# A change to a kernel

A Trainium2 kernel in raw Bass. Each change is traced through the code before it is run; then its result is given, and at the end why.

## The inputs

From the reference program:

~~~python
kernel_name = 'mk_prb_d2_jaxref_r4_60d1b3'
~~~

The reference program's inputs, by name, type and shape:

~~~text
L0_attn_x: float32 [2, 2048, 256]
L0_attn_W_z: float32 [256, 256]
L0_attn_W_params: float32 [96, 256]
L0_attn_conv_w: float32 [256, 1, 4]
L0_attn_W_dt: float32 [256, 64]
L0_attn_b_dt: float32 [256]
L0_attn_A_log: float32 [256, 16]
L0_attn_D: float32 [256]
L0_attn_W_out: float32 [256, 256]
L0_ffn_controller: float32 [256, 16, 4]
L0_ffn_f1: float32 [256, 16, 4, 64]
L0_ffn_f2: float32 [16, 4, 64, 256]
L0_ffn_bias: float32 [16, 4, 64]
L1_attn_fw_Win: float32 [256, 1024]
L1_attn_fw_convw: float32 [512, 4]
L1_attn_fw_convb: float32 [512]
L1_attn_fw_Wx: float32 [512, 48]
L1_attn_fw_Wdt: float32 [16, 512]
L1_attn_fw_bdt: float32 [512]
L1_attn_fw_Alog: float32 [512, 16]
L1_attn_fw_D: float32 [512]
L1_attn_fw_Wout: float32 [512, 256]
L1_attn_bw_Win: float32 [256, 1024]
L1_attn_bw_convw: float32 [512, 4]
L1_attn_bw_convb: float32 [512]
L1_attn_bw_Wx: float32 [512, 48]
L1_attn_bw_Wdt: float32 [16, 512]
L1_attn_bw_bdt: float32 [512]
L1_attn_bw_Alog: float32 [512, 16]
L1_attn_bw_D: float32 [512]
L1_attn_bw_Wout: float32 [512, 256]
L1_attn_fwn_w: float32 [256]
L1_attn_fwn_b: float32 [256]
L1_attn_fin_w: float32 [256]
L1_attn_fin_b: float32 [256]
L1_attn_ff_W1: float32 [256, 512]
L1_attn_ff_b1: float32 [512]
L1_attn_ff_W2: float32 [512, 256]
L1_attn_ff_b2: float32 [256]
L1_ffn_W_exp: float32 [256, 1024]
L1_ffn_b_exp: float32 [1024]
L1_ffn_up_weights: float32 [10, 512, 2, 2]
L1_ffn_up_bias: float32 [1024]
L1_ffn_down_weights: float32 [10, 512, 2, 2]
L1_ffn_W_con: float32 [1024, 256]
L1_ffn_b_con: float32 [256]
L1_ffn_down_bias: float32 [256]
~~~

## The kernel

This version passes the check below. Parts that the changes do not touch are left out, as marked.

~~~python
from contextlib import ExitStack
import concourse.bass as bass
from concourse import mybir
ALU = mybir.AluOpType
ACT = mybir.ActivationFunctionType
F32 = mybir.dt.float32
BF16 = mybir.dt.bfloat16
AX = mybir.AxisListType
P = 128
E = 256
C = E // P
B = 2
L = 2048
T = B * L
TT = 512
TC = 1024
NS = 16
# ... lines 18 to 22 left out
CREDIT = 2
EPS = 1e-5
ds = bass.ds
class Mem:
# ... lines 27 to 29 left out
    def sb(self, name, shape, dt=F32):
        return self.ctx.enter_context(self.nc.sbuf_tensor(f"{self.tag}_{name}", shape, dt))
    def ps(self, name, shape, dt=F32):
        return self.ctx.enter_context(self.nc.psum_tensor(f"{self.tag}_{name}", shape, dt))
    def sem(self, name):
        Mem.used.append(self.nc.alloc_semaphore(name=f"{self.tag}_{name}"))
        return Mem.used[-1]
# ... lines 37 to 40 left out
def constants(nc, k):
    with ExitStack() as ctx:
        m = Mem(nc, ctx, "const")
        zeroed, step = m.sem("zeroed"), m.sem("step")
# ... lines 45 to 51 left out
        def _(pool):
            pool.memset(k.ident[:], 0.0).then_inc(step, 1)
            pool.wait_ge(step, 1)
            pool.affine_select(out=k.ident[:], in_=k.ident[:], compare_op=ALU.not_equal, fill=1.0,
                               base=0, pattern=[[-1, P]], channel_multiplier=1).then_inc(step, 1)
# ... lines 57 to 62 left out
def layernorm(nc, k, src, load=None, save=None, before=None):
    with ExitStack() as ctx:
        m = Mem(nc, ctx, "ln" if load is not None else "ln1")
        stat, var = m.ps("mean", [P, 2, TT]), m.ps("var", [P, 2, TT])
        sq = m.sb("sq", [P, 2, C, TT])
        logv, r0, r2, ra, rstd = (m.sb(n, [P, 2, TT]) for n in ("logv", "r0", "r2", "ra", "rstd"))
# ... lines 69 to 71 left out
        set_up, mean_ready, centred = m.sem("set_up"), m.sem("mean_ready"), m.sem("centred")
        squared, var_ready, root, root_ready = m.sem("squared"), m.sem("var_ready"), m.sem("root"), m.sem("root_ready")
        logged, newton, normed, saved = m.sem("logged"), m.sem("newton"), m.sem("normed"), m.sem("saved")
# ... lines 75 to 145 left out
        def _(act):
            act.preload_act_table_set("natural_log_exp_and_others")
            act.wait_ge(set_up, 1)
            with act.Fori(0, B) as b:
                def squares(q):
# ... lines 151 to 153 left out
                    act.activation(sq[:, q % 2], k.xn[:, :, b, ds(PAD + q * TT, TT)], ACT.Square,
                                   scale=2.0).then_inc(squared, 1)
# ... lines 156 to 193 left out
def scan_counts(it, g):
    return it * UNITS + g * NS
class ScanRing:
    def __init__(self, m):
        banks = m.ps("banks", [P, 8, TT])
        self.banks = banks
        self.decay = [banks[:, 2 * j:2 * j + 2, :] for j in range(2)]
        self.chat = banks[:, 4:6, :]
        self.y = banks[:, 6:8, :]
        self.drive = m.sb("drive", [P, 2, TC])
        self.h = m.sb("h", [P, 2, TC])
        self.prod = m.sb("prod", [P, 2, TC])
        self.decay_ready = m.sem("decay_ready")
        self.drive_ready = m.sem("drive_ready")
        self.scan_done = m.sem("scan_done")
        self.prod_ready = m.sem("prod_ready")
        self.chat_ready = m.sem("chat_ready")
        self.sum_done = m.sem("sum_done")
def flat(ap):
    return ap.rearrange("p a t -> p (a t)")
# ... lines 214 to 227 left out
def mixer0(nc, k, acc):
# ... lines 229 to 233 left out
    with ExitStack() as ctx:
# ... lines 235 to 239 left out
        ea, neg_a, mask, keep = (m.sb(n, [P, C * NS]) for n in ("ea", "neg_a", "mask", "keep"))
# ... lines 241 to 249 left out
        parts = m.sb("parts", [96, L], BF16)
        state = m.sb("state", [P, C * (NS + 1)])
        decay_sb = m.sb("decay", [P, 2, TC])
        r = ScanRing(m)
        banks = r.banks
        flatb = banks[:].rearrange("p a t -> p (a t)")
        y_banks = [banks[:, 2:4, :], banks[:, 6:8, :]]
        z_banks = flatb[:, 0:2 * TT]
# ... lines 258 to 290 left out
        def _(pool):
            selectors(pool, k, sel_built)
            with pool.Fori(0, B) as b:
# ... lines 294 to 302 left out
                for g in range(G):
                    with pool.Fori(0, NS // 2) as n2:
                        for j in range(2):
                            un = scan_counts(b, g) + n2 * 2 + j
# ... lines 307 to 310 left out
        def _(act):
# ... lines 312 to 317 left out
            with act.Fori(0, B) as b:
# ... lines 319 to 344 left out
                def pair(g, n2):
                    c = blocks[g][0]
                    for j in range(2):
                        un = scan_counts(b, g) + n2 * 2 + j
                        at = n2 * 2 + (c * NS + j)
                        col = slice(at, at + 1) if isinstance(at, int) else ds(at, 1)
                        act.wait_ge(r.scan_done, CREDIT + un - 1)
                        act.activation(r.drive[:, j, :], part(dd, g), ACT.Copy, scale=mask[:, col]).then_inc(mask_ready, 1)
                        act.activation(decay_sb[:, j, :], part(dt, g), ACT.Exp, scale=neg_a[:, col]).then_inc(r.decay_ready, 1)
                        act.wait_ge(r.scan_done, CREDIT + un)
                        if isinstance(at, int) and n2 * 2 + j == 0:
                            continue
                        act.activation(state[:, at + c:at + c + 1] if isinstance(at, int) else state[:, ds(at + c, 1)],
                                       r.h[:, 1 - j, TC - 1:TC], ACT.Copy)
# ... lines 359 to 377 left out
        def _(dve):
# ... lines 379 to 399 left out
            with dve.Fori(0, B) as b:
# ... lines 401 to 455 left out
                def pair(g, n2):
                    c = blocks[g][0]
                    for j in range(2):
                        un = scan_counts(b, g) + n2 * 2 + j
                        at = n2 * 2 + (c * NS + j)
                        fixed = isinstance(at, int)
                        dve.wait_ge(r.decay_ready, un + 1)
                        dve.wait_ge(r.drive_ready, un + 1)
                        dve.wait_ge(r.prod_ready, CREDIT + un - 1)
                        dve.tensor_tensor_scan(r.h[:, j, :], decay_sb[:, j, :], r.drive[:, j, :],
                                               state[:, at + c + 1:at + c + 2] if fixed else state[:, ds(at + c + 1, 1)],
                                               ALU.mult, ALU.add).then_inc(r.scan_done, 1)
                        dve.wait_ge(r.sum_done, CREDIT + un - 1)
                        dve.tensor_scalar(diag_r[:, j, :], k.ident[:], reff[:, at:at + 1] if fixed else reff[:, ds(at, 1)],
                                          None, ALU.mult)
                        dve.wait_ge(r.scan_done, CREDIT + un + 1)
                        dve.wait_ge(r.chat_ready, un + 1)
                        dve.tensor_tensor(r.prod[:, j, :], flat(r.chat), r.h[:, j, :],
                                          ALU.mult).then_inc(r.prod_ready, 1)
                def gate_y(g):
                    yg = part(u, g, 1)
                    dve.wait_ge(r.sum_done, CREDIT + scan_counts(b, g) + NS)
                    dve.tensor_tensor(yg, flat(y_banks[g % 2]), yg, ALU.subtract).then_inc(y_step, 1)
                    dve.wait_ge(y_step, b * G + (g + 1))
                    dve.wait_ge(gate_ready, b * G + (g + 1))
                    dve.tensor_tensor(yg, yg, part(dd, g), ALU.mult).then_inc(gated, 1)
# ... lines 482 to 494 left out
        def _(pe):
# ... lines 496 to 503 left out
            with pe.Fori(0, B) as b:
# ... lines 505 to 536 left out
                def spread_c(un, n, hf):
                    for q in range(2):
                        o = hf * TC + q * TT
                        mm = pe.matmul(r.chat[:, q, :], k.sel[:, n, :] if isinstance(n, int) else k.sel[:, ds(n, 1), :],
                                       parts[:, o:o + TT], start=True, stop=True)
                    mm.then_inc(r.chat_ready, 1)
                def add(g, j, first=False):
                    for q in range(2):
                        mm = pe.matmul(y_banks[g % 2][:, q, :], diag_r[:, j, :], r.prod[:, j, q * TT:(q + 1) * TT],
                                       start=first, stop=True, skip_group_check=True)
                    mm.then_inc(r.sum_done, 1)
                SLICE = 2 * TC // NS
                def z_slice(g, s):
                    c, hf = blocks[g]
                    for kk in range(C):
                        mm = pe.matmul(z_banks[:, s * SLICE:(s + 1) * SLICE] if isinstance(s, int)
                                       else z_banks[:, ds(s * SLICE, SLICE)], wz[:, kk, c * P:(c + 1) * P],
                                       k.xn[:, kk, b, ds(s * SLICE + (hf * TC + PAD), SLICE)],
                                       start=kk == 0, stop=kk == C - 1)
                    return mm
                for g in range(G):
                    hf = blocks[g][1]
                    base = scan_counts(b, g)
# ... lines 560 to 567 left out
                    with pe.Fori(1, NS // 2 - 1) as n2:
                        for j in range(2):
                            un = base + n2 * 2 + j
# ... lines 571 to 597 left out
def experts0(nc, k, acc):
# ... lines 599 to 606 left out
    with ExitStack() as keep:
        perm_t = Mem(nc, keep, "exp").sb("perm_t", [P, T])
        with ExitStack() as ctx:
# ... lines 610 to 624 left out
            banks = m.ps("banks", [P, 8, TT])
# ... lines 626 to 630 left out
            stored = [m.sem(f"stored{j}") for j in range(2)]
# ... lines 632 to 748 left out
            def _(pe):
                pe.sem_inc(fill_ready, 8)
                pe.sem_inc(sel_ready, 1)
# ... lines 752 to 803 left out
class Combine:
    def __init__(self, acc, perm_t, z):
        self.acc, self.perm_t, self.z = acc, perm_t, z
    def place(self, m):
        self.zp = m.sb("zp", [P, 2, TT // 32, E])
        self.out = m.ps("out", [P, 2, C, TT])
        self.z_loaded = [m.sem(f"z_loaded{j}") for j in range(2)]
        self.out_ready = m.sem("out_ready")
        self.added = m.sem("added")
    def load(self, sp, i, i2, j):
        zr = self.z.rearrange("b (q r h) s d -> (h s) (b q) r d", h=2, r=TT // 32)
        sp.wait_ge(self.out_ready, i + 1)
        sp.dma_start(self.zp[:, j], zr[:, ds(i, 1)].rearrange("p q r d -> p (q r) d")).then_inc(self.z_loaded[j], 16)
    def products(self, pe, i, i2, j):
# ... lines 818 to 823 left out
        mm.then_inc(self.out_ready, 1)
    def add(self, dve, i, j):
        dve.wait_ge(self.out_ready, 2 + (i + 1))
        ac = self.acc[:, :, ds(i * TT, TT)]
        dve.tensor_tensor(ac, self.out[:, j], ac, ALU.add).then_inc(self.added, 1)
class Mixer1Weights:
    D2, R, MB = 512, 16, 4
# ... lines 831 to 850 left out
def mixer1(nc, k, w, way, y_in, y_out_dram):
    D2, R, MB = w.D2, w.R, w.MB
    a = k.a
    bw = way == "bw"
    NC = L // TC
    NP = B * NC
    assert NC == 2
    with ExitStack() as ctx:
        m = Mem(nc, ctx, way)
        win, wout, wx, wdt, taps, alog = w.win, w.wout, w.wx, w.wdt, w.taps, w.alog
        convb, bdt, dcol = w.small[:, 0, :], w.small[:, 1, :], w.small[:, 2, :]
        norm, norm_s = m.sb("norm", [P, 2, C]), m.sb("norm_s", [P, 2, C])
        neg_a = m.sb("neg_a", [P, MB * NS])
        diag_d = m.sb("diag_d", [P, MB, P])
        consts = m.sb("consts", [P, 4])
# ... lines 866 to 898 stand in the diff
            both = ExitStack()
            b = both.enter_context(eng.Fori(0, B))
            tc = both.enter_context(eng.Fori(0, NC))
            return both, b, b * NC + tc, tc, ((tc * -TC) + (L - TC)) if bw else tc * TC
        def before(b, tc):
            return b * L + tc * (L + TC) if bw else b * L + tc * TC + TC
        @block.sync
        def _(sp):
            sp.dma_start(norm[:], a["fwn"]).then_inc(loaded, 16)
            if not bw:
                sp.wait_ge(cleared, 1)
                w.load(sp, a, "fw", loaded)
            to = y_out_dram.rearrange("(c p) t -> p c t", p=P)
            if bw:
                sp.dma_start(yf, k.x1.rearrange("(c p) t -> p c t", p=P)[:, :, 0:TC]).then_inc(yf_loaded, 16)
            both, b, it, tc, t0 = passes(sp)
            with both:
# ... lines 916 to 922 stand in the diff
                                 ).then_inc(yf_loaded, 16)
            if not bw:
                sp.wait_ge(out_ready, NP)
                w.load(sp, a, "bw", next_loaded)
                sp.wait_ge(next_loaded, w.LOADS)
            sp.wait_ge(y_out, NP + 1)
            sp.dma_start(to[:, :, before(B, 0):before(B, 0) + TC], res).then_inc(stored, 16)
            sp.wait_ge(stored, NP * 16 + 16)
        @block.gpsimd
        def _(pool):
            both, b, it, tc, t0 = passes(pool)
            with both:
                pool.wait_ge(split, it * 5 + 5)
                def log_add(g):
                    pool.wait_ge(log_done, it * MB + (g + 1))
                    pool.wait_ge(soft_step, it * 2 * MB + 2 * (g + 1))
                    pool.tensor_tensor(lg[g % 2], lg[g % 2], off[g % 2], ALU.add).then_inc(log_sum, 1)
                def times_u(g):
                    pool.wait_ge(soft_done, it * MB + (g + 1))
                    pool.wait_ge(u_ready, it * MB + (g + 1))
                    pool.tensor_tensor(dtu[:, g, :], dt[:, g, :], u[:, g, :], ALU.mult).then_inc(dtu_ready, 1)
                log_add(0)
                for g in range(1, MB):
# ... lines 946 to 962 stand in the diff
                act.wait_ge(centred, i + 1)
                act.activation(sq, res, ACT.Square).then_inc(squared, 1)
            def post_root(i):
                act.wait_ge(var_ready, i + 1)
                act.activation(logv, stat, ACT.Ln, bias=eps).then_inc(logged, 1)
                act.wait_ge(logged, i + 1)
                act.activation(r0, logv, ACT.Exp, scale=-0.5).then_inc(root, 1)
                act.wait_ge(root, i + 1)
                act.activation(r2, r0, ACT.Square).then_inc(root_ready, 1)
            act.preload_act_table_set("natural_log_exp_and_others")
            act.wait_ge(loaded, LOADS)
            act.activation(alog[:], alog[:], ACT.Exp).then_inc(ea_ready, 1)
            act.wait_ge(setup, 1)
            both, b, it, tc, t0 = passes(act)
            with both:
                act.wait_ge(r.scan_done, CREDIT + it * UNITS)
                act.wait_ge(r.sum_done, CREDIT + it * UNITS)
# ... lines 980 to 982 left out
                for g in range(MB):
# ... lines 984 to 986 left out
                    x0 = PAD if bw else 0
# ... lines 988 to 990 left out
                    act.activation(x_slot[g % 2], flatb[:, x_bank[g % 2] * TT:x_bank[g % 2] * TT + PAD + TC],
                                   ACT.Copy).then_inc(xi_kept, 1)
                    act.wait_ge(xi_kept, it * MB + (g + 1))
                    act.activation(u[:, g, :], x_slot[g % 2][:, x0:x0 + TC], ACT.Identity, bias=convb[:, g:g + 1],
                                   scale=taps[:, g, 0:1]).then_inc(tap0, 1)
# ... lines 996 to 1002 left out
                act.activation(dtin, flatb[64:64 + R, par_bank * TT:par_bank * TT + TC], ACT.Copy).then_inc(dtin_kept, 1)
                def softplus_parts(g):
                    s = g % 2
                    x = flatb[:, dt_bank[s] * TT:dt_bank[s] * TT + TC]
                    act.wait_ge(dt_ready, it * MB + (g + 1))
                    if g > 1:
                        act.wait_ge(soft_done, it * MB + (g - 1))
                    act.activation(lin[s], x, ACT.Identity, bias=bdt[:, g:g + 1])
                    act.activation(ex[s], x, ACT.Abs, bias=bdt[:, g:g + 1]).then_inc(abs_done, 1)
                    act.wait_ge(abs_done, it * MB + (g + 1))
# ... lines 1013 to 1057 stand in the diff
                                   ACT.Copy).then_inc(saved, 1)
                gate(MB - 1)
            post_square(NP)
            post_root(NP)
        @block.vector
        def _(dve):
            def post_centre(i):
                dve.wait_ge(summed, i + 1)
                dve.wait_ge(mean_ready, i + 1)
                for c in range(C):
                    ins = dve.tensor_tensor(res[:, c, :], res[:, c, :], stat, ALU.subtract)
                ins.then_inc(centred, 1)
            def post_norm(i):
                dve.wait_ge(root_ready, i + 1)
                dve.scalar_tensor_tensor(out=ra, in0=stat, scalar=EPS,
                                         in1=r2, op0=ALU.add,
                                         op1=ALU.mult).then_inc(newton, 1)
                dve.wait_ge(newton, i * 2 + 1)
                dve.scalar_tensor_tensor(out=rstd, in0=ra, scalar=-3.0, in1=r0, op0=ALU.add,
                                         op1=ALU.mult).then_inc(newton, 1)
                dve.wait_ge(newton, i * 2 + 2)
                dve.wait_ge(centred, i + 1)
                for c in range(C):
                    ins = dve.scalar_tensor_tensor(out=res[:, c, :], in0=res[:, c, :], scalar=norm_s[:, 0, c:c + 1],
                                                   in1=rstd, op0=ALU.mult, op1=ALU.mult)
                ins.then_inc(scaled if bw else y_out, 1)
                if bw:
                    dve.wait_ge(scaled, i + 1)
                    dve.wait_ge(yf_loaded, i * 16 + 16)
                    for c in range(C):
                        ins = dve.scalar_tensor_tensor(out=res[:, c, :], in0=res[:, c, :], scalar=norm_s[:, 1, c:c + 1],
                                                       in1=yf[:, c, :], op0=ALU.add, op1=ALU.add)
                    ins.then_inc(y_out, 1)
            if not bw:
# ... lines 1092 to 1096 left out
            dve.memset(res, 0.0).then_inc(summed, 1)
            dve.memset(state[:], 0.0)
            dve_credits(dve, r)
            dve.wait_ge(summed, 1)
            dve.wait_ge(loaded, LOADS)
            dve.wait_ge(ea_ready, 1)
            for g in range(MB):
                dve.tensor_scalar(diag_d[:, g, :], k.ident[:], dcol[:, g:g + 1], None, ALU.mult)
            dve.tensor_scalar(norm_s[:, 0, :], norm[:, 0, :], -0.5, None, ALU.mult)
            dve.tensor_scalar(norm_s[:, 1, :], norm[:, 1, :], 2.0, None, ALU.mult)
            dve.tensor_scalar(neg_a[:], alog[:], -1.0, None, ALU.mult).then_inc(setup, 1)
            dve.wait_ge(setup, 1)
            both, b, it, tc, t0 = passes(dve)
            with both:
                for g in range(MB):
                    for t in range(1, KC):
# ... lines 1113 to 1116 left out
                        x0 = PAD - t if bw else t
# ... lines 1118 to 1123 left out
                split_rows(dve, split, it, flatb[0:32, par_bank * TT:par_bank * TT + TC], parts, None, mid, rest)
                def rounded_off(g):
                    s = g % 2
                    dve.wait_ge(exp_done, it * MB + (g + 1))
                    if g > 1:
                        dve.wait_ge(log_sum, it * MB + (g - 1))
                    dve.tensor_scalar(off[s], ex[s], 1.0, -1.0, ALU.add, ALU.add).then_inc(soft_step, 1)
                    dve.wait_ge(soft_step, it * 2 * MB + (2 * g + 1))
                    dve.scalar_tensor_tensor(out=off[s], in0=off[s], scalar=-1.0, in1=ex[s], op0=ALU.mult,
                                             op1=ALU.add).then_inc(soft_step, 1)
                def step_size(g):
# ... lines 1135 to 1183 stand in the diff
                                  k.xn[:, :, b, ds(t0 + PAD, TC)], ALU.add).then_inc(summed, 1)
            post_centre(NP)
            post_norm(NP)
        @block.tensor
        def _(pe):
            def post_mean(i):
                pe.wait_ge(summed, i + 1)
                for q in range(2):
                    for c in range(C):
                        mm = pe.matmul(banks[:, q, :], k.mean[:], res[:, c, q * TT:(q + 1) * TT],
                                       start=c == 0, stop=c == C - 1)
                mm.then_inc(mean_ready, 1)
            def post_var(i):
                pe.wait_ge(squared, i + 1)
                for q in range(2):
                    for c in range(C):
                        mm = pe.matmul(banks[:, q, :], k.mean[:], sq[:, c, q * TT:(q + 1) * TT],
                                       start=c == 0, stop=c == C - 1)
                mm.then_inc(var_ready, 1)
            pe.sem_inc(r.sum_done, CREDIT)
# ... lines 1204 to 1206 left out
            with both:
                for g in range(MB):
                    if g > 1:
                        pe.wait_ge(xi_kept, it * MB + (g - 1))
                    for q, n in ((0, TT), (1, TT), (2, PAD)):
                        for c in range(C):
                            mm = pe.matmul(banks[:, x_bank[g % 2] + q, 0:n], win[:, c, g * P:(g + 1) * P],
                                           k.xn[:, c, b, ds(t0 + ((PAD if bw else 0) + q * TT), n)],
# ... lines 1215 to 1220 left out
                for g in range(MB):
                    pe.wait_ge(u_ready, it * MB + (g + 1))
                    for q in range(2):
                        mm = pe.matmul(banks[0:64 + R, par_bank + q, :], wx[:, g, :], u[:, g, q * TT:(q + 1) * TT],
                                       start=g == 0, stop=g == MB - 1)
                mm.then_inc(par_ready, 1)
                def step_rows(g):
                    if g > 1:
                        pe.wait_ge(abs_done, it * MB + (g - 1))
                    for q in range(2):
# ... lines 1231 to 1245 stand in the diff
                pe.wait_ge(newton, it * 2 + 1)
                step_rows(1)
                pe.wait_ge(split, it * 5 + 5)
# ... lines 1249 to 1304 stand in the diff
                                       u[:, g, q * TT:(q + 1) * TT], start=g == 0, stop=g == MB - 1)
# ... lines 1306 to 1312 stand in the diff
                        project(c, g)
                pe.wait_ge(gated, it * MB + MB)
                project(1, MB - 1)
                project(0, MB - 1).then_inc(out_ready, 1)
            post_mean(NP)
            post_var(NP)
H = 1024
HB = H // P
LANE = 7
ACROSS = 3
def butterflies(nc, k, up, down, spare, fac, loads):
    with ExitStack() as ctx:
        m = Mem(nc, ctx, "fly")
        swap, mat = m.sb("swap", [P, LANE, P]), m.sb("mat", [P, 4, P])
        banks = m.ps("banks", [P, 4, TT])
        swapped, half, mat_ready = m.sem("swapped"), m.sem("half"), m.sem("mat_ready")
        turned, kept = m.sem("turned"), m.sem("kept")
        scaled, crossed, ready = ([m.sem(f"{n}{w}") for w in range(2)] for n in ("scaled", "crossed", "ready"))
        width = up.shape[2]
        filled = m.sem("filled")
        loaded = [m.sem(f"loaded{n}") for n in range(3)]
# ... lines 1334 to 1337 left out
        def across_act(act, w):
            for n in range(ACROSS):
# ... lines 1340 to 1342 left out
                for j in range(HB):
                    act.activation(b[:, j, :], a[:, j, :], ACT.Copy,
                                   scale=fac[:, way[w][3], way[w][2] + n, j:j + 1]).then_inc(scaled[w], 1)
        def across_dve(dve, w):
            for n in range(ACROSS):
# ... lines 1348 to 1351 left out
                for j in range(HB):
                    dve.wait_ge(scaled[w], n * HB + j + 1)
# ... lines 1354 to 1367 left out
        def _(dve):
            dve.memset(down[:, :, E:width], 0.0).then_inc(filled, 1)
            for n in range(LANE):
                s = 1 << n
                for side in range(2):
                    ins = dve.tensor_copy(swap[:, n, :].rearrange("p (a two s) -> p a two s", two=2, s=s)[:, :, side, :],
                                          k.ident[:].rearrange("p (a two s) -> p a two s", two=2, s=s)[:, :, 1 - side, :])
# ... lines 1375 to 1379 left out
            with dve.Fori(0, LANE) as n:
                for j in range(HB):
                    i = n * (2 * HB) + 2 * j
                    for w in range(2):
                        dve.wait_ge(turned, i + w + 1)
                        dve.tensor_scalar(mat[:, (2 * j + w) % 4, :], k.ident[:], fac[:, way[w][3], ds(n + way[w][1], 1), j],
# ... lines 1386 to 1395 left out
        def _(pe):
            pe.sem_inc(turned, 4)
# ... lines 1398 to 1409 left out
        def _(act):
            act.sem_inc(kept, 4)
# ... lines 1412 to 1414 left out
            with act.Fori(0, LANE) as n:
                for j in range(HB):
                    for w in range(2):
                        i = n * (2 * HB) + (2 * j + w)
                        act.wait_ge(turned, 4 + (i + 1))
                        act.activation(way[w][0][:, j, :], banks[:, (2 * j + w) % 4, 0:width], ACT.Copy).then_inc(kept, 1)
# ... lines 1421 to 1423 left out
def last(nc, k, out):
# ... lines 1425 to 1428 left out
    with ExitStack() as keep:
# ... lines 1430 to 1444 left out
        with ExitStack() as ctx:
# ... lines 1446 to 1448 left out
            res, sq, o = m.sb("res", [P, C, TT]), m.sb("sq", [P, C, TT]), m.sb("o", [P, 2, C, TT])
            logv, r0, ra, rb, rstd = (m.sb(n, [P, TT]) for n in ("logv", "r0", "ra", "rb", "rstd"))
            eps = m.sb("eps", [P, 1])
            banks = m.ps("banks", [P, 8, TT])
            (turned, w_ready, f_ready, f_kept, ff_ready, summed, up_ready, g_ready, mean_ready, centred, squared, var_ready,
             logged, root_ready, newton, step, down_ready, o_ready) = (m.sem(n) for n in (
                 "turned w_ready f_ready f_kept ff_ready summed up_ready g_ready mean_ready centred squared var_ready "
                 "logged root_ready newton step down_ready o_ready").split())
            loaded = [m.sem(f"loaded{j}") for j in range(2)]
            stored = [m.sem(f"stored{j}") for j in range(2)]
            slot_free = m.sem("slot_free")
# ... lines 1460 to 1472 left out
            def _(pool):
                od = out.rearrange("(c p) t -> p c t", p=P)
                pool.sem_inc(slot_free, 1)
                with pool.Fori(0, NT // 2) as i2:
                    for j in range(2):
                        i = i2 * 2 + j
                        pool.wait_ge(o_ready, 2 + (i + 1))
                        pool.dma_start(od[:, :, ds(i * TT, TT)], o[:, j]).then_inc(stored[j], 16)
# ... lines 1481 to 1612 left out
def program(nc, a, out):
    Mem.used = []
    with ExitStack() as ctx:
        m = Mem(nc, ctx, "kept")
        k = Kept()
        k.ident = m.sb("ident", [P, P])
        k.mean = m.sb("mean", [P, P])
        k.sel = m.sb("sel", [96, 32, P], BF16)
# ... lines 1621 to 1623 left out
        k.yf, k.y = (nc.dram_tensor(n, (E, L + T), F32, kind="Internal").ap() for n in ("fw_scratch", "both_scratch"))
# ... lines 1625 to 1636 left out
def _factors(w, upward):
# ... lines 1638 to 1640 left out
    for stage in range(LANE + ACROSS):
        s = 1 << stage
        bit, pair = i // s % 2, i // (2 * s) * s + i % s
# ... lines 1644 to 1689 left out
~~~

## The check

Each version is built for the chip and then run in the instruction-level simulator with its race detector on. The run must end, and the outputs must be finite and agree with the reference within bounds. A version can fail by a data race, a semaphore race, a deadlock, NaN or inf, wrong values, a read of memory that it has not written, or a refusal by the build. The simulator fills memory that was never written with NaN and refuses most reads of bytes that still belong to an earlier tile.

## Change 1, to the kernel above

~~~diff
--- before.py
+++ after.py
@@ -866,33 +866,34 @@
         one, eps, carry = consts[:, 0:1], consts[:, 1:2], consts[:, 2:4]
         u, dt, dtu = m.sb("u", [P, MB, TC]), m.sb("dt", [P, MB, TC]), m.sb("dtu", [P, MB, TC])
         parts = m.sb("parts", [96, TC], BF16)
-        brep = m.sb("brep", [P, NS, TC])
+        crep = m.sb("crep", [P, NS, TC])
         state = m.sb("state", [P, MB * (NS + 1)])
         decay_sb = m.sb("decay", [P, 2, TC])
         r = ScanRing(m)
         banks = r.banks
         flatb = banks[:].rearrange("p a t -> p (a t)")
-        y_banks = [banks[:, 2:4, :], banks[:, 6:8, :]]
+        drive = [flat(banks[:, 2:4, :]), flat(banks[:, 4:6, :])]
+        y_bank = banks[:, 6:8, :]
         z_banks = flatb[:, 0:2 * TT]
         stat = flatb[:, 0:2 * TT]
         x_bank = [5, 2]
         par_bank = 6
         dt_bank = [2, 0]
-        b_bank = [4 + n % 2 * 2 for n in range(10)] + [2, 0, 4, 6, 2, 0]
+        c_bank = [4 + n % 2 * 2 for n in range(10)] + [2, 0, 4, 6, 2, 0]
         x_slot = [flat(r.prod)[:, 0:PAD + TC], flat(decay_sb)[:, 0:PAD + TC]]
         lin, ex, lg, off = ([r.drive[:, 0, :], r.prod[:, 0, :]], [r.drive[:, 1, :], r.prod[:, 1, :]],
                             [r.h[:, 0, :], decay_sb[:, 0, :]], [r.h[:, 1, :], decay_sb[:, 1, :]])
         mid, rest, dtin = dtu[0:32, 1, 0:TC // 2].bitcast(BF16), dtu[0:32, 2, :], dtu[0:R, 3, :]
-        res, sq, logv, r0, r2, ra, rstd, yf = (brep[:, 14:16], brep[:, 12:14], brep[:, 11], brep[:, 10], brep[:, 9],
-                                               brep[:, 8], brep[:, 7], brep[:, 5:7])
+        res, sq, logv, r0, r2, ra, rstd, yf = (crep[:, 14:16], crep[:, 12:14], crep[:, 11], crep[:, 10], crep[:, 9],
+                                               crep[:, 8], crep[:, 7], crep[:, 5:7])
         (loaded, cleared, ea_ready, setup, xi_ready, xi_kept, tap0, tap_done, u_ready, par_ready, dtin_kept, split,
-         dt_ready, abs_done, exp_done, log_done, soft_step, log_sum, soft_done, dtu_ready, b_spread, b_act, b_dve,
-         b_free, started, saved, z_ready, gate_ready, gated, out_ready, summed, mean_ready, centred, squared,
-         var_ready, logged, root, root_ready, newton, scaled, y_out, stored, yf_loaded, next_loaded) = (m.sem(n) for n in (
+         dt_ready, abs_done, exp_done, log_done, soft_step, log_sum, soft_done, dtu_ready, c_spread, c_act, c_dve,
+         c_free, started, saved, z_ready, gate_ready, gated, out_ready, summed, mean_ready, centred, squared,
+         var_ready, logged, root, root_ready, newton, scaled, y_out, stored, yf_loaded, next_loaded, b_spread) = (m.sem(n) for n in (
              "loaded cleared ea_ready setup xi_ready xi_kept tap0 tap_done u_ready par_ready dtin_kept split "
-             "dt_ready abs_done exp_done log_done soft_step log_sum soft_done dtu_ready b_spread b_act b_dve "
-             "b_free started saved z_ready gate_ready gated out_ready summed mean_ready centred squared "
-             "var_ready logged root root_ready newton scaled y_out stored yf_loaded next_loaded").split())
+             "dt_ready abs_done exp_done log_done soft_step log_sum soft_done dtu_ready c_spread c_act c_dve "
+             "c_free started saved z_ready gate_ready gated out_ready summed mean_ready centred squared "
+             "var_ready logged root root_ready newton scaled y_out stored yf_loaded next_loaded b_spread").split())
         LOADS = 16 + (0 if bw else w.LOADS)
         block = ctx.enter_context(nc.Block())
         def passes(eng):
@@ -916,7 +917,7 @@
                 sp.wait_ge(y_out, it + 1)
                 sp.dma_start(to[:, :, ds(before(b, tc), TC)], res).then_inc(stored, 16)
                 sp.wait_ge(stored, it * 16 + 16)
-                sp.sem_inc(b_free, 1)
+                sp.sem_inc(c_free, 1)
                 if bw:
                     sp.wait_ge(gated, it * MB + MB)
                     sp.dma_start(yf, y_in.rearrange("(c p) t -> p c t", p=P)[:, :, ds(b * L + (t0 + L), TC)]
@@ -946,17 +947,15 @@
                     log_add(g)
                     times_u(g - 1)
                 times_u(MB - 1)
+                pool.wait_ge(c_act, it * 8 + 8)
+                pool.wait_ge(c_dve, it * 8 + 8)
                 for g in range(MB):
-                    with pool.Fori(0, NS // 2) as n2:
-                        for j in range(2):
-                            un = scan_counts(it, g) + n2 * 2 + j
-                            if g == 0:
-                                pool.wait_ge(b_act, it * 8 + n2 + 1)
-                                pool.wait_ge(b_dve, it * 8 + n2 + 1)
-                                pool.wait_ge(dtu_ready, it * MB + MB)
-                            pool.wait_ge(r.scan_done, CREDIT + un - 1)
-                            pool.tensor_tensor(r.drive[:, j, :], brep[:, ds(n2 * 2 + j, 1), :].rearrange("p n t -> p (n t)"),
-                                               dtu[:, g, :], ALU.mult).then_inc(r.drive_ready, 1)
+                    for n in range(NS):
+                        un = scan_counts(it, g) + n
+                        pool.wait_ge(r.scan_done, CREDIT + un + 1)
+                        pool.wait_ge(r.sum_done, CREDIT + un - 1)
+                        pool.tensor_tensor(r.prod[:, n % 2, :], crep[:, n, :], r.h[:, n % 2, :],
+                                           ALU.mult).then_inc(r.prod_ready, 1)
         @block.scalar
         def _(act):
             def post_square(i):
@@ -1013,45 +1012,42 @@
                     act.activation(ex[s], ex[s], ACT.Exp, scale=-1.0).then_inc(exp_done, 1)
                     act.wait_ge(exp_done, it * MB + (g + 1))
                     act.activation(lg[s], ex[s], ACT.Ln, bias=one).then_inc(log_done, 1)
-                def keep_b(n):
+                def keep_c(n):
                     if n == 2:
                         act.wait_ge(y_out, it + 1)
                     if n == 14:
-                        act.wait_ge(b_free, it + 1)
-                    act.wait_ge(b_spread, it * NS + n + 1)
-                    act.activation(brep[:, n, :], flatb[:, b_bank[n] * TT:b_bank[n] * TT + TC], ACT.Copy).then_inc(b_act, 1)
+                        act.wait_ge(c_free, it + 1)
+                    act.wait_ge(c_spread, it * NS + n + 1)
+                    act.activation(crep[:, n, :], flatb[:, c_bank[n] * TT:c_bank[n] * TT + TC], ACT.Copy).then_inc(c_act, 1)
                 for g in range(MB):
                     softplus_parts(g)
-                    keep_b(2 * g)
+                    keep_c(2 * g)
                 for n in range(2 * MB, NS, 2):
-                    keep_b(n)
+                    keep_c(n)
                 act.wait_ge(soft_done, it * MB + MB)
                 act.wait_ge(started, it + 1)
-                def pair(g, n2):
-                    for j in range(2):
-                        un = scan_counts(it, g) + n2 * 2 + j
-                        at = n2 * 2 + (g * NS + j)
-                        act.wait_ge(r.scan_done, CREDIT + un - 1)
-                        act.activation(decay_sb[:, j, :], dt[:, g, :], ACT.Exp,
-                                       scale=neg_a[:, ds(at, 1)] if not isinstance(at, int)
-                                       else neg_a[:, at:at + 1]).then_inc(r.decay_ready, 1)
+                def unit(g, n):
+                    un = scan_counts(it, g) + n
+                    at = g * NS + n
+                    act.wait_ge(r.scan_done, CREDIT + un - 1)
+                    act.activation(decay_sb[:, n % 2, :], dt[:, g, :], ACT.Exp,
+                                   scale=neg_a[:, at:at + 1]).then_inc(r.decay_ready, 1)
+                    if n:
                         act.wait_ge(r.scan_done, CREDIT + un)
-                        if isinstance(at, int) and n2 * 2 + j == 0:
-                            continue
-                        act.activation(state[:, ds(at + g, 1)] if not isinstance(at, int)
-                                       else state[:, at + g:at + g + 1],
-                                       r.h[:, 1 - j, 0:1] if bw else r.h[:, 1 - j, TC - 1:TC], ACT.Copy)
+                        act.activation(state[:, at + g:at + g + 1],
+                                       r.h[:, 1 - n % 2, 0:1] if bw else r.h[:, 1 - n % 2, TC - 1:TC], ACT.Copy)
                 def gate(g):
                     act.wait_ge(z_ready, it * MB + (g + 1))
                     act.wait_ge(r.drive_ready, scan_counts(it, g) + NS)
                     act.activation(dtu[:, g, :], z_banks, ACT.Silu).then_inc(gate_ready, 1)
                     act.preload_act_table_set("natural_log_exp_and_others")
                 for g in range(MB):
-                    pair(g, 0)
+                    unit(g, 0)
+                    unit(g, 1)
                     if g:
                         gate(g - 1)
-                    with act.Fori(1, NS // 2) as n2:
-                        pair(g, n2)
+                    for n in range(2, NS):
+                        unit(g, n)
                     act.wait_ge(r.scan_done, CREDIT + scan_counts(it, g) + NS)
                     last = g * (NS + 1) + NS
                     act.activation(state[:, last:last + 1], r.h[:, 1, 0:1] if bw else r.h[:, 1, TC - 1:TC],
@@ -1135,49 +1131,51 @@
                     dve.wait_ge(log_sum, it * MB + (g + 1))
                     dve.scalar_tensor_tensor(out=dt[:, g, :], in0=lin[g % 2], scalar=0.0, in1=lg[g % 2], op0=ALU.max,
                                              op1=ALU.add).then_inc(soft_done, 1)
-                def keep_b(n):
+                def keep_c(n):
                     if n == 15:
-                        dve.wait_ge(b_free, it + 1)
-                    dve.wait_ge(b_spread, it * NS + n + 1)
-                    dve.tensor_copy(brep[:, n, :], flatb[:, b_bank[n] * TT:b_bank[n] * TT + TC]).then_inc(b_dve, 1)
+                        dve.wait_ge(c_free, it + 1)
+                    dve.wait_ge(c_spread, it * NS + n + 1)
+                    dve.tensor_copy(crep[:, n, :], flatb[:, c_bank[n] * TT:c_bank[n] * TT + TC]).then_inc(c_dve, 1)
                 post_norm(it)
                 dve.wait_ge(y_out, it + 1)
                 rounded_off(0)
                 for g in range(MB):
-                    keep_b(2 * g + 1)
+                    keep_c(2 * g + 1)
                     step_size(g)
                     if g + 1 < MB:
                         rounded_off(g + 1)
                 for n in range(2 * MB + 1, NS, 2):
-                    keep_b(n)
+                    keep_c(n)
                 dve.tensor_scalar(state[:], state[:], carry[:, ds(tc, 1)], None, ALU.mult).then_inc(started, 1)
                 dve.wait_ge(started, it + 1)
                 step = slice(None, None, -1) if bw else slice(None)
-                def pair(g, n2):
-                    for j in range(2):
-                        un = scan_counts(it, g) + n2 * 2 + j
-                        at = n2 * 2 + (1 + g * (NS + 1) + j)
-                        dve.wait_ge(r.decay_ready, un + 1)
-                        dve.wait_ge(r.drive_ready, un + 1)
-                        dve.wait_ge(r.prod_ready, CREDIT + un - 1)
-                        dve.tensor_tensor_scan(r.h[:, j, step], decay_sb[:, j, step], r.drive[:, j, step],
-                                               state[:, at:at + 1] if isinstance(at, int) else state[:, ds(at, 1)],
-                                               ALU.mult, ALU.add).then_inc(r.scan_done, 1)
-                        dve.wait_ge(r.scan_done, CREDIT + un + 1)
-                        dve.wait_ge(r.chat_ready, un + 1)
-                        dve.wait_ge(r.sum_done, CREDIT + un - 1)
-                        dve.tensor_tensor(r.prod[:, j, :], flat(r.chat), r.h[:, j, :],
-                                          ALU.mult).then_inc(r.prod_ready, 1)
+                def drives(g, n):
+                    un = scan_counts(it, g) + n
+                    dve.wait_ge(b_spread, un + 1)
+                    dve.tensor_tensor(drive[n % 2], drive[n % 2], dtu[:, g, :], ALU.mult).then_inc(r.drive_ready, 1)
+                def scans(g, n):
+                    un = scan_counts(it, g) + n
+                    at = g * (NS + 1) + n + 1
+                    dve.wait_ge(r.decay_ready, un + 1)
+                    dve.wait_ge(r.drive_ready, un + 1)
+                    dve.wait_ge(r.prod_ready, CREDIT + un - 1)
+                    dve.tensor_tensor_scan(r.h[:, n % 2, step], decay_sb[:, n % 2, step], drive[n % 2][:, step],
+                                           state[:, at:at + 1], ALU.mult, ALU.add).then_inc(r.scan_done, 1)
                 def gate_y(g):
                     dve.wait_ge(r.sum_done, CREDIT + scan_counts(it, g) + NS)
                     dve.wait_ge(gate_ready, it * MB + (g + 1))
-                    dve.tensor_tensor(u[:, g, :], flat(y_banks[g % 2]), dtu[:, g, :], ALU.mult).then_inc(gated, 1)
+                    dve.tensor_tensor(u[:, g, :], flat(y_bank), dtu[:, g, :], ALU.mult).then_inc(gated, 1)
+                dve.wait_ge(dtu_ready, it * MB + MB)
+                drives(0, 0)
                 for g in range(MB):
-                    pair(g, 0)
-                    if g:
-                        gate_y(g - 1)
-                    with dve.Fori(1, NS // 2) as n2:
-                        pair(g, n2)
+                    for n in range(NS):
+                        if n + 1 < NS:
+                            drives(g, n + 1)
+                        elif g + 1 < MB:
+                            drives(g + 1, 0)
+                        scans(g, n)
+                        if g and n == 1:
+                            gate_y(g - 1)
                 gate_y(MB - 1)
                 dve.wait_ge(out_ready, it + 1)
                 dve.tensor_tensor(res, banks[:, 0:4, :].rearrange("p (c q) t -> p c (q t)", c=C),
@@ -1231,15 +1229,15 @@
                         mm = pe.matmul(banks[:, dt_bank[g % 2] + q, :], wdt[:, g * P:(g + 1) * P],
                                        dtin[:, q * TT:(q + 1) * TT], start=True, stop=True)
                     mm.then_inc(dt_ready, 1)
-                def spread_b(n):
+                def spread_c(n):
                     if n in (10, 11):
                         pe.wait_ge(abs_done, it * MB + MB)
                     elif n > 1:
-                        pe.wait_ge(b_act if n % 2 == 0 else b_dve, it * 8 + (n // 2 if n < 10 else n // 2 - 1))
+                        pe.wait_ge(c_act if n % 2 == 0 else c_dve, it * 8 + (n // 2 if n < 10 else n // 2 - 1))
                     for q in range(2):
-                        mm = pe.matmul(banks[:, b_bank[n] + q, :], k.sel[:, n, :],
+                        mm = pe.matmul(banks[:, c_bank[n] + q, :], k.sel[:, NS + n, :],
                                        parts[:, q * TT:(q + 1) * TT], start=True, stop=True)
-                    mm.then_inc(b_spread, 1)
+                    mm.then_inc(c_spread, 1)
                 pe.wait_ge(dtin_kept, it + 1)
                 pe.wait_ge(xi_kept, it * MB + MB)
                 step_rows(0)
@@ -1249,56 +1247,51 @@
                 for n in range(NS):
                     if n in (2, 4):
                         step_rows(1 + n // 2)
-                    spread_b(n)
-                pe.wait_ge(b_act, it * 8 + 8)
-                pe.wait_ge(b_dve, it * 8 + 8)
+                    spread_c(n)
+                pe.wait_ge(c_act, it * 8 + 8)
+                pe.wait_ge(c_dve, it * 8 + 8)
                 pe.wait_ge(abs_done, it * MB + MB)
-                def spread_c(un, n):
+                def spread_b(g, n):
+                    un = scan_counts(it, g) + n
+                    pe.wait_ge(r.scan_done, CREDIT + un - 1)
                     for q in range(2):
-                        mm = pe.matmul(r.chat[:, q, :], k.sel[:, NS + n, :] if isinstance(n, int)
-                                       else k.sel[:, ds(n + NS, 1), :], parts[:, q * TT:(q + 1) * TT],
-                                       start=True, stop=True)
-                    mm.then_inc(r.chat_ready, 1)
-                def add(g, j):
+                        mm = pe.matmul(drive[n % 2][:, q * TT:(q + 1) * TT], k.sel[:, n, :],
+                                       parts[:, q * TT:(q + 1) * TT], start=True, stop=True)
+                    mm.then_inc(b_spread, 1)
+                def add(g, n):
+                    un = scan_counts(it, g) + n
+                    pe.wait_ge(r.prod_ready, CREDIT + un + 1)
                     for q in range(2):
-                        mm = pe.matmul(y_banks[g % 2][:, q, :], k.ident[:], r.prod[:, j, q * TT:(q + 1) * TT],
+                        mm = pe.matmul(y_bank[:, q, :], k.ident[:], r.prod[:, n % 2, q * TT:(q + 1) * TT],
                                        start=False, stop=True, skip_group_check=True)
                     mm.then_inc(r.sum_done, 1)
                 SLICE = 2 * TC // NS
                 def z_slice(g, n2):
                     for c in range(C):
-                        mm = pe.matmul(z_banks[:, n2 * SLICE:(n2 + 1) * SLICE] if isinstance(n2, int)
-                                       else z_banks[:, ds(n2 * SLICE, SLICE)],
+                        mm = pe.matmul(z_banks[:, n2 * SLICE:(n2 + 1) * SLICE],
                                        win[:, c, D2 + g * P:D2 + (g + 1) * P],
                                        k.xn[:, c, b, ds(t0 + n2 * SLICE + PAD, SLICE)],
                                        start=c == 0, stop=c == C - 1)
                     return mm
+                spread_b(0, 0)
+                spread_b(0, 1)
                 for g in range(MB):
-                    base = scan_counts(it, g)
-                    if g == 0:
-                        spread_c(base, 0)
-                    if g > 1:
-                        pe.wait_ge(gated, it * MB + (g - 1))
+                    if g:
+                        pe.wait_ge(gated, it * MB + g)
                     for q in range(2):
-                        pe.matmul(y_banks[g % 2][:, q, :], diag_d[:, g, :], u[:, g, q * TT:(q + 1) * TT], start=True,
+                        pe.matmul(y_bank[:, q, :], diag_d[:, g, :], u[:, g, q * TT:(q + 1) * TT], start=True,
                                   stop=True, skip_group_check=True)
-                    with pe.Fori(0, NS // 2 - 1) as n2:
-                        for j in range(2):
-                            un = base + n2 * 2 + j
-                            pe.wait_ge(r.prod_ready, CREDIT + un + 1)
-                            spread_c(un + 1, n2 * 2 + (j + 1))
-                            add(g, j)
-                        if g:
-                            pe.wait_ge(gate_ready, it * MB + g)
-                        z_slice(g, n2)
-                    pe.wait_ge(r.prod_ready, CREDIT + base + NS - 1)
-                    spread_c(base + NS - 1, NS - 1)
-                    add(g, 0)
+                    for n in range(NS):
+                        if n + 2 < NS:
+                            spread_b(g, n + 2)
+                        elif g + 1 < MB:
+                            spread_b(g + 1, n + 2 - NS)
+                        if n % 2 == 0 and n:
+                            if g and n == 2:
+                                pe.wait_ge(gate_ready, it * MB + g)
+                            z_slice(g, n // 2 - 1)
+                        add(g, n)
                     z_slice(g, NS // 2 - 1).then_inc(z_ready, 1)
-                    pe.wait_ge(r.prod_ready, CREDIT + base + NS)
-                    if g + 1 < MB:
-                        spread_c(base + NS, 0)
-                    add(g, 1)
                 def project(c, g):
                     for q in range(2):
                         mm = pe.matmul(banks[:, 2 * c + q, :], wout[:, g, c * P:(c + 1) * P],
@@ -1306,7 +1299,7 @@
                     return mm
                 for c in (1, 0):
                     if c == 1:
-                        pe.wait_ge(gated, it * MB + 3)
+                        pe.wait_ge(gated, it * MB + MB - 1)
                     else:
                         pe.wait_ge(gate_ready, it * MB + MB)
                     for g in range(MB - 1):
~~~

### Trace

1. The diff, hunk by hunk.
   - Allocations: `brep` becomes `crep`, the same [P, NS, TC]. `drive` becomes two PSUM pairs, banks 2-3 and 4-5. `y_banks` becomes the single `y_bank`, banks 6-7. `b_*` semaphores become `c_*`, and `b_spread` is added at the end of the list.
   - Sync: `b_free` becomes `c_free`.
   - Pool: the B times dtu product goes; the product `crep * r.h` into `r.prod` comes in.
   - Scalar: `keep_c`, and `unit(g, n)` unrolled, with `gate(g - 1)` after `unit(g, 1)`.
   - Vector: `keep_c`, `drives`, `scans`, and `gate_y` on `y_bank`, called after `scans(g, 1)`.
   - Tensor: `spread_c` in the preparation, `spread_b(g, n)` two units ahead, `add(g, n)`, `wait_ge(gated, it * MB + g)` at the head of each g, and the projection wait `MB - 1`.

2. Names and sizes. `crep` has `brep`'s shape, so SBUF does not grow. The semaphore tuple and its string both end in `b_spread`, with `c_spread c_act c_dve c_free` at the same places in each. `k.sel` has 32 rows: C uses `NS + n`, up to 31, and B uses n, up to 15. Both closed.

3. Is `crep` written before Pool reads it? ACT writes even n and DVE odd n, 8 each. Pool waits `c_act` and `c_dve` at `it * 8 + 8` before its first product. All 16 slots are complete.

4. Are the new operands legal? `drives` reads `drive[n % 2]` in PSUM and `dtu` in SBUF, and writes fp32 PSUM. `scans` has decay in SBUF and drive in PSUM. The Trainium skill's PSUM page permits VectorE one tensor input from PSUM, and each has just one. Pool's product names `r.prod`, `crep` and `r.h`, all SBUF, so the ban on GpSimd in PSUM is not touched. Closed.

5. Are banks 2-7 free when the units begin? `c_bank` for n = 10..15 is 2, 0, 4, 6, 2, 0. PE waits `c_act`, `c_dve` at 8 and `abs_done` at MB before `spread_b(0, 0)`, which covers the readers of banks 0-7 in the preparation. Bank pair 6-7 then takes `diag_d` at g = 0 with `start=True`. Closed.

6. Slot reuse of `drive`. `spread_b` for unit un waits `scan_done >= CREDIT + un - 1`, meaning scans 0..un-2 are done. For un = 2 it needs 3, so scan 0 is done; for un = 15 it needs 16, so scan 13 is done. PE therefore writes pair un % 2 only after its last reader, and DVE does not touch that pair again until `b_spread` arrives. No bank conflict.

7. Slot reuse of `r.h` and `r.prod`. The scan of un waits `prod_ready >= CREDIT + un - 1`, so product un-2 has read its h. ACT's copy of h from unit un-1 precedes the exponential of un+1 in ACT's queue, which is strict FIFO, and scan un+1 waits for that exponential. Pool waits `sum_done >= CREDIT + un - 1`, so sum un-2 has read its product. Closed.

8. State columns. `unit(g, n)` writes column g * 17 + n with h of unit n-1; `scans(g, n)` reads g * 17 + n + 1. For g = 1, n = 2, ACT writes 19 and the scan reads 20. The column written was read by the scan already waited for. Closed.

9. Steady state within g = 0, as a cycle question: can DVE and PE starve each other? PE at trip n issues `spread_b(0, n + 2)`, needing scan n, then `add(0, n)`, needing product n. DVE at trip n issues `drives(0, n + 1)`, then `scans(0, n)`. At n = 0, `drives(0, 1)` needs `b_spread >= 2`, supplied by the two calls before the loop. At n = 1, `drives(0, 2)` needs 3, from PE's trip 0, which needs only scan 0. At n = 7, `drives(0, 8)` needs 9, supplied by PE trip 6 after scan 6. The chain moves.

10. The seam between g = 0 and g = 1. PE trip 14 issues `spread_b(1, 0)` (unit 16), and trip 15 issues `spread_b(1, 1)` (unit 17), since n + 2 - NS = 1. `b_spread` then stands at 18. PE finishes `add(0, 15)` and the last `z_slice`, raises `z_ready` to 1, and comes to g = 1:
    `if g: pe.wait_ge(gated, it * MB + g)`, which needs `gated >= 1` at it = 0.
    PE's next `spread_b` is `spread_b(1, 2)` in trip 0 of the inner loop, after this wait and the diagonal matmuls.

11. Who raises `gated` to 1? Only `gate_y(0)`. DVE calls it in g = 1 under `if g and n == 1: gate_y(g - 1)`. What stands before it on DVE?
    - g = 1, n = 0: `drives(1, 1)`, un = 17, needs `b_spread >= 18`, which passes; then `scans(1, 0)`.
    - g = 1, n = 1: `drives(1, 2)` comes first, un = 18, and does `dve.wait_ge(b_spread, un + 1)`, so it needs 19.
    `b_spread` stands at 18, and its nineteenth increment is on the `spread_b(1, 2)` that PE has not reached.

12. Is there another way out? `b_spread` is incremented only in `spread_b`, on PE. `gated` is incremented only in `gate_y`, on DVE, after `scans(1, 1)`. `gate_y` itself also needs `sum_done` at CREDIT + 16, which PE has supplied, and `gate_ready`. ACT needs `scan_done >= CREDIT + 17` for `unit(1, 1)`, which scan (1, 0) gives, so ACT can run `gate(0)`; this does not help DVE, held earlier. The waits on each engine are in program order, so PE waits for `gated` 1, behind DVE's wait for `b_spread` 19, behind PE. The cycle is closed at it = 0.

13. The old form differed: it alternated two y pairs and waited only `gated, it * MB + (g - 1)` for g > 1, so the next block's matmuls could start before the previous gate. With one `y_bank` the wait is a true dependency, and the lookahead of two spreads falls one short of the three that DVE needs before `gate_y`.

14. The remaining places. `project` for c = 1 writes banks 2-3, the former drive[0]; PE has passed `add(3, 15)` by then, so scan 63 is done. For c = 0, banks 0-1 wait on `gate_ready`. `gate(g)` waits `drive_ready` at the end of g, so the reads of `dtu[:, g]` are over. `prod_ready` is now raised by Pool; the body of `dve_credits` is left out, and nothing printed makes it a fault.

15. Weighing. No race, stale read or illegal operand appears in the printed lines before the seam. The stop at the start of block g = 1 in the first pass of `mixer1` does not depend on timing: 18 spreads exist and 19 are needed. The forecast is a hang.

Verdict before the run: it deadlocks (chance of passing: 3 in 100).

### Result

The version deadlocked.

~~~text
DeadlockException: Deadlock detected!
simulate(): machine quiescent with 16 timeline(s) still parked — deadlock:
  Core 0: DVE waits for PE, PE waits for DVE.
  The program has branches, so an instruction said to be still to come may never run.
  Core 0: DVE is stuck at I-5881 (TensorTensor, kernel.py:1155): fw_b_spread (Sem150) is 18 and must be >= 19. PE I-6511 (Matmult, kernel.py:1258) adds 1 on each pass of its loop, and PE is stuck in that loop at I-6776; 63 more instructions would add to it.
  Core 0: PE is stuck at I-6776 (Matmult, kernel.py:1282): fw_gated (Sem134) is 0 and must be >= 1. DVE I-5888 (TensorTensor, kernel.py:1167) would add 1, but comes 4 instructions after I-5881, where DVE is stuck; 3 more instructions would add to it.
  Core 0: SP is stuck at I-11681 (FusedRegOps, just before kernel.py:918): fw_y_out (Sem146) is 1 and must be >= 2. DVE I-5654 (TensorScalarPtr, kernel.py:1077) adds 1 on each pass of its loop, and DVE is stuc
~~~

## Trying a fix

Steps 10 to 12 found it: `fw_b_spread` 18 against 19 is DVE's `drives(1, 2)`, and `fw_gated` 0 against 1 is PE's wait before the diagonal matmuls. `gate_y(g - 1)` must precede `drives(g, 2)`; one `y_bank` makes PE's wait necessary.

~~~diff
--- before.py
+++ after.py
@@ -1170,4 +1170,6 @@
                 for g in range(MB):
                     for n in range(NS):
+                        if g and n == 1:
+                            gate_y(g - 1)
                         if n + 1 < NS:
                             drives(g, n + 1)
@@ -1175,6 +1177,4 @@
                             drives(g + 1, 0)
                         scans(g, n)
-                        if g and n == 1:
-                            gate_y(g - 1)
                 gate_y(MB - 1)
                 dve.wait_ge(out_ready, it + 1)
~~~

After `scans(g, 0)`, ACT can finish `unit(g, 1)` and `gate(g - 1)`. PE has already supplied the last sum and `z_ready`, so `gate_y(g - 1)` raises `gated` and PE can issue `spread_b(g, 2)`. No count or allocation changes. The risk is a fault hidden after the first seam, or in the left-out credits now that Pool raises `prod_ready`; the printed orderings for slots and banks hold, so a pass is likelier than not. Chance of passing: 80 in 100.

The patched version passed the check.

The run confirms that the seam cycle is gone and that no later fault trips the check; the patched version was not run on a chip. The cause's "must precede `drives(g, 2)`" is too strong: by the counts, `spread_b(g, 2)` ahead of PE's `gated` wait would also supply the missing increment. The patch cures the deadlock, but holds `scans(g, 1)` behind the gate.

## Why change 1 failed

The deciding rule comes from the code: each engine's stream meets its waits in order, and each awaited increment stands behind the other engine's wait. Before the change, two `y_banks` pairs let PE start g = 1 with no `gated` wait, and the C spreads of units 16 and 17, which DVE needed before `gate_y(0)`, did not stand behind a wait for that gate. A chip would hang as well, since these are real semaphore waits.

The trace in hindsight. Steps 10 to 12 decided it and hold. Step 11's order on DVE, `drives(1, 2)` before `gate_y(0)`, matches the message placing the gate product 4 instructions after the stuck one. Step 14 left `dve_credits` open, since its body is left out; the printed part of the deadlock report does not name `prod_ready`, and the patched version does not change that call. The first result did not test the findings of steps 5 to 8 past the seam; the patched version keeps those waits and passed the check.

To carry over. When a change merges two alternating buffers into one and adds lookahead on both sides, count at each block seam how many items the producer issues before its wait for the buffer, and how many the consumer demands before the instruction that frees it.
